# Setup phase reordered: the first group's inputs are loaded, split and transposed among the weight loads, and TensorE starts its steps on a narrower semaphore

A Trainium2 kernel in raw Bass, reviewed for correctness before it was run.

## The reference

~~~python
import numpy as np
import jax
import jax.numpy as jnp
def _softmax(x, axis=-1):
    return jax.nn.softmax(x, axis=axis)
def _gelu(x):
    return jax.nn.gelu(x, approximate=True)
def _silu(x):
    return jax.nn.silu(x)
def _sigmoid(x):
    return jax.nn.sigmoid(x)
def _layernorm(x, axis=-1, eps=1e-05):
    m = jnp.mean(x, axis=axis, keepdims=True)
    v = jnp.var(x, axis=axis, keepdims=True)
    return (x - m) / jnp.sqrt(v + eps)
def _scatter_add(tgt, idx, src, axis=0):
    return tgt.at[idx].add(src)
def _segment_sum(src, seg, n):
    return jax.ops.segment_sum(src, seg, n)
kernel_name = 'mk_adj_resnorm_d2_adj_r2_930bb2'
def setup_inputs(seed: int=0):
    np.random.seed(seed)
    _w = jnp.asarray
    def _rec_inputs():
        import jax
        import jax.numpy as jnp
        _gk = jax.random.key(seed)
        x = -0.0002422 + 1 * jax.random.normal(jax.random.fold_in(_gk, 1), (128, 128, 512), jnp.float32)
        _w = (1.0 + jnp.arange(128, dtype=jnp.float32)) ** (-0.5)
        _w = _w / _w.mean()
        _pij = jnp.clip(0.125 * _w[:, None] * _w[None, :], 0.0, 1.0)
        _a = jax.random.uniform(jax.random.fold_in(_gk, 2), (128, 128, 128)) < _pij
        adj = _a.astype(jnp.int32)
        return (x, adj)
    x, adj = _rec_inputs()
    def _L0_gnn_setup():
        import jax, jax.numpy as jnp
        import numpy as np
        IN_DIM = 512
        OUT_DIM = 512
        BATCH = 128
        NUM_OBJS = 100
        key = jax.random.key(seed)
        k1, k2, k3, k4, k5 = jax.random.split(key, 5)
        stdv = 1.0 / np.sqrt(OUT_DIM)
        feature = jax.random.normal(k1, (BATCH, NUM_OBJS, IN_DIM), dtype=jnp.float32)
        graph = jax.random.randint(k2, (BATCH, NUM_OBJS, NUM_OBJS), 0, 2, dtype=jnp.int32)
        weight = jax.random.uniform(k3, (IN_DIM, OUT_DIM), dtype=jnp.float32, minval=-stdv, maxval=stdv)
        wq = jax.random.uniform(k4, (IN_DIM, OUT_DIM), dtype=jnp.float32, minval=-stdv, maxval=stdv)
        wk = jax.random.uniform(k5, (IN_DIM, OUT_DIM), dtype=jnp.float32, minval=-stdv, maxval=stdv)
        return {'feature': feature, 'graph': graph, 'weight': weight, 'wq': wq, 'wk': wk}
    _L0_gnn_all = _L0_gnn_setup()
    _L0_gnn_in = {k: v for k, v in _L0_gnn_all.items() if k in ('weight', 'wq', 'wk')}
    del _L0_gnn_all
    def _L1_gnn_setup():
        import jax, jax.numpy as jnp
        import numpy as np
        import math
        D_MODEL = 512
        N_HEADS = 16
        D_HEAD = D_MODEL // N_HEADS
        B, S = (4, 1024)
        key = jax.random.key(seed)
        ks = jax.random.split(key, 10)
        x = jax.random.normal(ks[0], (B, S, D_MODEL), dtype=jnp.float32)
        mask = jax.random.randint(ks[1], (B, S, S), 0, 2, dtype=jnp.int32)
        eye = jnp.eye(S, dtype=jnp.int32)[None]
        mask = jnp.maximum(mask, eye)
        std = 1.0 / math.sqrt(D_MODEL)
        Wq = jax.random.normal(ks[2], (D_MODEL, D_MODEL), dtype=jnp.float32) * std
        Wk = jax.random.normal(ks[3], (D_MODEL, D_MODEL), dtype=jnp.float32) * std
        Wv = jax.random.normal(ks[4], (D_MODEL, D_MODEL), dtype=jnp.float32) * std
        Wo = jax.random.normal(ks[5], (D_MODEL, D_MODEL), dtype=jnp.float32) * std
        bq = jnp.zeros((D_MODEL,), dtype=jnp.float32)
        bk = jnp.zeros((D_MODEL,), dtype=jnp.float32)
        bv = jnp.zeros((D_MODEL,), dtype=jnp.float32)
        bo = jnp.zeros((D_MODEL,), dtype=jnp.float32)
        return {'x': x, 'mask': mask, 'Wq': Wq, 'bq': bq, 'Wk': Wk, 'bk': bk, 'Wv': Wv, 'bv': bv, 'Wo': Wo, 'bo': bo}
    _L1_gnn_all = _L1_gnn_setup()
    _L1_gnn_in = {k: v for k, v in _L1_gnn_all.items() if k in ('Wq', 'bq', 'Wk', 'bk', 'Wv', 'bv', 'Wo', 'bo')}
    del _L1_gnn_all
    return {'x': x, 'adj': adj, 'L0_gnn_weight': _L0_gnn_in['weight'], 'L0_gnn_wq': _L0_gnn_in['wq'], 'L0_gnn_wk': _L0_gnn_in['wk'], 'L1_gnn_Wq': _L1_gnn_in['Wq'], 'L1_gnn_bq': _L1_gnn_in['bq'], 'L1_gnn_Wk': _L1_gnn_in['Wk'], 'L1_gnn_bk': _L1_gnn_in['bk'], 'L1_gnn_Wv': _L1_gnn_in['Wv'], 'L1_gnn_bv': _L1_gnn_in['bv'], 'L1_gnn_Wo': _L1_gnn_in['Wo'], 'L1_gnn_bo': _L1_gnn_in['bo']}
def reference(x, adj, L0_gnn_weight, L0_gnn_wq, L0_gnn_wk, L1_gnn_Wq, L1_gnn_bq, L1_gnn_Wk, L1_gnn_bk, L1_gnn_Wv, L1_gnn_bv, L1_gnn_Wo, L1_gnn_bo):
    import jax
    import jax.numpy as jnp
    def _L0_gnn_ref(feature, graph, weight, wq, wk):
        import jax, jax.numpy as jnp
        import numpy as np
        IN_DIM = 512
        OUT_DIM = 512
        BATCH = 128
        NUM_OBJS = 100
        output = jnp.einsum('bni,io->bno', feature, weight)
        q = jnp.einsum('bni,io->bno', feature, wq)
        k = jnp.einsum('bni,io->bno', feature, wk)
        alpha = jnp.einsum('bno,bmo->bnm', q, k)
        alpha = jnp.maximum(alpha, 0.0) * (graph != 0).astype(alpha.dtype)
        alpha = jax.nn.softmax(alpha, axis=1)
        return jnp.einsum('bnm,bmo->bno', alpha, output)
    def _L1_gnn_ref(x, mask, Wq, bq, Wk, bk, Wv, bv, Wo, bo):
        import jax, jax.numpy as jnp
        import numpy as np
        import math
        D_MODEL = 512
        N_HEADS = 16
        D_HEAD = D_MODEL // N_HEADS
        B, S = (4, 1024)
        b, s, _ = x.shape
        scale = 1.0 / math.sqrt(D_HEAD)
        def heads(t):
            return t.reshape(b, s, N_HEADS, D_HEAD).transpose(0, 2, 1, 3)
        q = heads(x @ Wq + bq)
        k = heads(x @ Wk + bk)
        v = heads(x @ Wv + bv)
        scores = jnp.einsum('bhqd,bhkd->bhqk', q, k) * scale
        scores = jnp.where(mask[:, None] == 0, -jnp.inf, scores)
        attn = jax.nn.softmax(scores, axis=-1)
        out = jnp.einsum('bhqk,bhkd->bhqd', attn, v)
        out = out.transpose(0, 2, 1, 3).reshape(b, s, D_MODEL)
        return out @ Wo + bo
    x = _layernorm(x + _L0_gnn_ref(x, adj, L0_gnn_weight, L0_gnn_wq, L0_gnn_wk), axis=-1)
    x = _layernorm(x + _L1_gnn_ref(x, adj, L1_gnn_Wq, L1_gnn_bq, L1_gnn_Wk, L1_gnn_bk, L1_gnn_Wv, L1_gnn_bv, L1_gnn_Wo, L1_gnn_bo), axis=-1)
    return x
_drawn_inputs = setup_inputs
def setup_inputs(seed=0):
    import zlib
    import numpy as np
    out = dict(_drawn_inputs(seed))
    spreads = {'L1_gnn_bq': (0.0, 0.271),
     'L1_gnn_bk': (0.0, 0.8),
     'L1_gnn_bv': (0.0, 0.1),
     'L1_gnn_bo': (0.0, 0.1)}
    factors = {}
    for name, (base, spread) in spreads.items():
        noise = np.random.default_rng([zlib.crc32(name.encode()), seed]).standard_normal(out[name].shape)
        drawn = base * np.exp(spread * noise) if base else spread * noise
        out[name] = jnp.asarray(drawn.astype(out[name].dtype))
    for name, factor in factors.items():
        out[name] = (out[name] * factor).astype(out[name].dtype)
    return out
~~~

## The kernel before

This version passed the check below.

~~~python
from contextlib import ExitStack
import concourse.bass as bass
from concourse import mybir
F32 = mybir.dt.float32
F16 = mybir.dt.float16
I32 = mybir.dt.int32
ALU = mybir.AluOpType
ACT = mybir.ActivationFunctionType
AX_X = mybir.AxisListType.X
P = 128
EPS = 1e-5
HEADS = 16
DH = 32
GB = 4
KT = 4
D = KT * P
TOK = GB * P
QUADS = HEADS // 4
STEPS = GB * QUADS
X_SCALE = 8.0
W_SCALE = 32.0
PROJ = X_SCALE * W_SCALE
ALPHA_UNSCALE = 1.0 / (PROJ * X_SCALE)
P0_SCALE = 1024.0
P1_SCALE = 256.0
SCORE_UNSCALE = float(DH) ** -0.5 / (PROJ * PROJ)
MASKED = 1.0e30
SM_BUFS = 6
P_BUFS = 4
PT_BUFS = 4
PASS = [
    ("q", 2, 1), ("P", 14, 2), ("x_parts", 2, 0), ("k", 2, 1), ("exp", 15, 2), ("o", 2, 2), ("k", 3, 1), ("x_parts", 3, 0),
    ("oT", 2, 2), ("q", 3, 1), ("P", 15, 2), ("o_parts", 2, 2), ("v", 0, 1), ("exp", 0, 1), ("sm", 0, 1), ("S", 0, 1),
    ("sm", 1, 1), ("PV", 12, 2), ("sm", 2, 1), ("sm", 3, 1), ("pT", 0, 1), ("P", 0, 1), ("exp", 1, 1), ("pT", 1, 1),
    ("adjT", 0, 0), ("o", 3, 2), ("PV", 13, 2), ("pT", 2, 1), ("PV", 14, 2), ("v", 1, 1), ("PV", 15, 2), ("residual1", 0, 1),
    ("P", 1, 1), ("exp", 2, 1), ("sm", 4, 1), ("residual1", 1, 1), ("t", 0, 0), ("sm", 5, 1), ("pT", 3, 1), ("exp", 3, 1),
    ("adj01", 0, 0), ("S", 1, 1), ("P", 2, 1), ("t", 1, 0), ("sm", 6, 1), ("o_parts", 3, 2), ("P", 3, 1), ("t", 2, 0),
    ("exp", 4, 1), ("residual1", 2, 1), ("t", 3, 0), ("P", 4, 1), ("exp", 5, 1), ("oT", 3, 2), ("pT", 4, 1), ("sm", 7, 1),
    ("v", 2, 1), ("exp", 6, 1), ("alpha", 0, 0), ("alpha", 1, 0), ("p0", 0, 0), ("PV", 0, 1), ("p0", 1, 0), ("norm1", 1, 2),
    ("fin", 2, 2), ("v", 3, 1), ("PV", 1, 1), ("z", 0, 0), ("PV", 2, 1), ("z", 1, 0), ("S", 2, 1), ("o", 0, 1),
    ("norm1", 2, 2), ("pT", 5, 1), ("pT", 6, 1), ("pT", 7, 1), ("PV", 3, 1), ("oT", 0, 1), ("P", 5, 1), ("z", 2, 0),
    ("o_parts", 0, 1), ("residual1", 3, 1), ("pT", 8, 1), ("yT", 0, 0), ("yT", 1, 0), ("z", 3, 0), ("oT", 1, 1), ("P", 6, 1),
    ("exp", 7, 1), ("sm", 8, 1), ("P", 7, 1), ("fin", 3, 2), ("g", 0, 0), ("g", 1, 0), ("exp", 8, 1), ("P", 8, 1),
    ("yT", 2, 0), ("norm0", 0, 0), ("y_parts", 0, 0), ("g", 2, 0), ("norm0", 1, 0), ("yT", 3, 0), ("norm1", 3, 2),
    ("PV", 4, 1), ("y_parts", 1, 0), ("o", 1, 1), ("pT", 9, 1), ("PV", 5, 1), ("o_parts", 1, 1), ("load", 0, -1),
    ("sm", 9, 1), ("norm0", 2, 0), ("PV", 6, 1), ("PV", 7, 1), ("pT", 10, 1), ("pT", 11, 1), ("g", 3, 0), ("y_parts", 2, 0),
    ("exp", 9, 1), ("sm", 10, 1), ("sm", 11, 1), ("sm", 12, 1), ("xT", 0, -1), ("norm0", 3, 0), ("y_parts", 3, 0),
    ("P", 9, 1), ("fin", 0, 1), ("exp", 10, 1), ("xT", 1, -1), ("P", 10, 1), ("exp", 11, 1), ("sm", 13, 1), ("PV", 8, 1),
    ("S", 3, 1), ("pT", 12, 1), ("sm", 14, 1), ("xT", 2, -1), ("P", 11, 1), ("exp", 12, 1), ("P", 12, 1), ("pT", 13, 1),
    ("norm1", 0, 1), ("fin", 1, 1), ("exp", 13, 1), ("P", 13, 1), ("k", 0, 0), ("q", 0, 0), ("PV", 9, 1), ("x_parts", 0, -1),
    ("pT", 14, 1), ("k", 1, 0), ("mask_size", 0, 0), ("sm", 15, 1), ("x_parts", 1, -1), ("PV", 10, 1), ("xT", 3, -1),
    ("pT", 15, 1), ("mask", 0, 0), ("q", 1, 0), ("exp", 14, 1), ("PV", 11, 1),
]
FRONT_JOBS = ("t", "alpha", "z", "g", "q", "k", "v", "fin")
HI_JOBS = ("t", "z", "q", "k", "v")
def schedule(groups):
    ages = [age for _, _, age in PASS]
    return [(what, k, p - age) for p in range(min(ages), groups + max(ages)) for what, k, age in PASS if 0 <= p - age < groups]
def count(g, per_group, k):
    return g * per_group + k
def graph_layers(nc, x, adj, w0, wq0, wk0, wq, bq, wk, bk, wv, bv, wo, bo, out):
    groups = x.shape[0] // GB
    steps = schedule(groups)
    job_at = {step: n for n, step in enumerate(s for s in steps if s[0] in FRONT_JOBS)}
    hi_at = {step: n for n, step in enumerate(s for s in steps if s[0] in HI_JOBS)}
    x_d = x.rearrange("(g b) n d -> g b n d", b=GB)
    adj_d = adj.rearrange("(g b) n m -> g n b m", b=GB)
    out_d = out.rearrange("(g b) n d -> g b n d", b=GB)
    with ExitStack() as ctx:
        def sb(name, shape, dt=F32):
            return ctx.enter_context(nc.sbuf_tensor(name, shape, dt))
        def ps(name):
            return ctx.enter_context(nc.psum_tensor(name, [P, 512], F32))
        def sem(name):
            return ctx.enter_context(nc.semaphore(name))
        HI, LO = 0, 1
        W_A, W_0, W_Q, W_K, W_V, W_O = (sb(n, [P, 2, KT, D], F16) for n in ("W_A", "W_0", "W_Q", "W_K", "W_V", "W_O"))
        ident = sb("ident", [P, P])
        bqk = sb("bqk", [P, 2, KT])
        bvc = sb("bvc", [P, KT])
        bo_all = sb("bo_all", [P, D])
        mhalf = sb("mhalf", [P, 1])
        mone = sb("mone", [P, 1])
        x_sb = sb("x_sb", [P, GB, D])
        adj_i = sb("adj_i", [P, GB, P], I32)
        adj01 = sb("adj01", [P, GB, P], F16)
        adjT = sb("adjT", [P, GB, P], F16)
        x_p = sb("x_p", [P, GB, 2, D], F16)
        y_p = sb("y_p", [P, GB, 2, D], F16)
        xT = sb("xT", [P, GB, 2, KT, P], F16)
        yT = sb("yT", [P, GB, 2, KT, P], F16)
        bT = sb("bT", [P, 2, KT, TOK], F16)
        e0 = sb("e0", [P, GB, P])
        p0 = sb("p0", [P, 2, GB, P], F16)
        NMAX, NMAXU, SUM, INV, INVP = range(5)
        st0 = sb("st0", [P, 5, GB])
        y_sb = sb("y_sb", [P, GB, D])
        ln0 = sb("ln0", [P, GB, 11])
        qk = sb("qk", [P, 2, 2, 2, KT, TOK], F16)
        keys = sb("keys", [P, 3, GB])
        maskb = sb("maskb", [P, GB, P])
        v_p = sb("v_p", [P, 2, GB, D], F16)
        yb = sb("yb", [P, GB, D])
        sm = sb("sm", [P, SM_BUFS, 4, P])
        nmax = sb("nmax", [P, SM_BUFS, 4])
        e1 = sb("e1", [P, 2, 4, P])
        esum = sb("esum", [P, 2, HEADS])
        einv = sb("einv", [P, HEADS])
        p_p = sb("p_p", [P, P_BUFS, 2, 4 * P], F16)
        pT = sb("pT", [P, PT_BUFS, 2, 4, P], F16)
        o_sb = sb("o_sb", [P, D])
        o_p = sb("o_p", [P, 2, D], F16)
        oT = sb("oT", [P, 2, KT, P], F16)
        z_sb = sb("z_sb", [P, 2, D])
        ln1 = sb("ln1", [P, 2, 11])
        fbank = [ps(f"front{i}") for i in range(3)]
        s_bank = [ps(f"s_bank{i}") for i in range(4)]
        pv_bank = ps("pv_bank")
        w_loaded = [sem(f"w_loaded{n}") for n in range(6)]
        bias_loaded = sem("bias_loaded")
        ident_zero = sem("ident_zero")
        consts_ready = sem("consts_ready")
        turned = sem("turned")
        turned_q = sem("turned_q")
        turned_k = sem("turned_k")
        a_full = sem("a_full")
        w_hi = sem("w_hi")
        bv_ready = sem("bv_ready")
        bias_ready = sem("bias_ready")
        bo_added = sem("bo_added")
        setup_done = sem("setup_done")
        x_loaded = sem("x_loaded")
        adj_loaded = sem("adj_loaded")
        f_full = sem("f_full")
        f_hi = sem("f_hi")
        f_free = sem("f_free")
        adj01_ready = sem("adj01_ready")
        xT_turned = sem("xT_turned")
        adjT_turned = sem("adjT_turned")
        yhi_ready = sem("yhi_ready")
        ylo_ready = sem("ylo_ready")
        yT_turned = sem("yT_turned")
        xhi_ready = sem("xhi_ready")
        xlo_ready = sem("xlo_ready")
        a_max = sem("a_max")
        a_maxu = sem("a_maxu")
        a_exp = sem("a_exp")
        a_inv = sem("a_inv")
        a_invp = sem("a_invp")
        p0hi_ready = sem("p0hi_ready")
        p0_ready = sem("p0_ready")
        bn0 = sem("bn0")
        var0 = sem("var0")
        moments0 = sem("moments0")
        rstd0 = sem("rstd0")
        shift0 = sem("shift0")
        y_ready = sem("y_ready")
        keys_any = sem("keys_any")
        keys_inv = sem("keys_inv")
        keys_big = sem("keys_big")
        mask_ready = sem("mask_ready")
        yb_ready = sem("yb_ready")
        s_full = sem("s_full")
        sm_ready = sem("sm_ready")
        nmax_ready = sem("nmax_ready")
        exp_done = sem("exp_done")
        phi_ready = sem("phi_ready")
        plo_ready = sem("plo_ready")
        pT_turned = [sem(f"pT_turned{n}") for n in range(PT_BUFS)]
        pv_done = sem("pv_done")
        einv_ready = sem("einv_ready")
        o_ready = sem("o_ready")
        ohi_ready = sem("ohi_ready")
        olo_ready = sem("olo_ready")
        oT_turned = sem("oT_turned")
        bn1 = sem("bn1")
        var1 = sem("var1")
        moments1 = sem("moments1")
        rstd1 = sem("rstd1")
        shift1 = sem("shift1")
        out_ready = sem("out_ready")
        out_stored = [sem(f"out_stored{n}") for n in range(2)]
        def wait(eng, s, value):
            if not (isinstance(value, int) and value <= 0):
                eng.wait_ge(s, value)
        def run_steps(step):
            for what, k, g in steps:
                step(what, k, g)
        def jobs_done(g, *job):
            return job_at[(*job, g)] + 1
        def his_done(g, *job):
            return hi_at[(*job, g)] + 1
        def front_bank(g, *job):
            return fbank[job_at[(*job, g)] % len(fbank)]
        def raw(words):
            return words.bitcast(F32).rearrange("p (t o) -> p t o", t=KT)
        raw_q0 = y_sb[:, :, :]
        raw_k0 = yb[:, :, :]
        raw_w = [raw(x_p[:, :, :, :].rearrange("p a b c -> p (a b c)")), raw(v_p[:, :, :, :].rearrange("p a b c -> p (a b c)")),
                 raw(yT[:, :, :, :, :].rearrange("p a b c d -> p (a b c d)")), raw(bT[:, :, :, :].rearrange("p a b c -> p (a b c)"))]
        raw_o = sm[:, 0:4, :, :].rearrange("p a b c -> p a (b c)")
        raw_w.append(raw_o)
        q0T = raw(qk[:, 0, 0, :, :, :].rearrange("p a b c -> p (a b c)"))
        k0T = raw(qk[:, 0, 1, :, :, :].rearrange("p a b c -> p (a b c)"))
        split = [W_0, W_Q, W_K, W_V, W_O]
        setup_bank = fbank + s_bank + [pv_bank]
        bv_all = o_sb[:, :].rearrange("p (t n) -> p t n", t=KT)
        SETUP = 10
        block = ctx.enter_context(nc.Block())
        @block.sync
        def _(sp):
            for n, (dst, w) in enumerate([(raw_q0, wq0), (raw_k0, wk0)]):
                sp.dma_start(dst, w.rearrange("(t p) o -> p t o", p=P)).then_inc(w_loaded[0], 16)
            for n, w in enumerate([w0, wq, wk, wv, wo]):
                sp.dma_start(raw_w[n], w.rearrange("(t p) o -> p t o", p=P)).then_inc(w_loaded[n + 1], 16)
            for dst, b in [(bqk[:, 0, :], bq), (bqk[:, 1, :], bk), (bvc[:, :], bv)]:
                sp.dma_start(dst, b.rearrange("(t p) -> p t", p=P), allow_slow_non_contiguous=True).then_inc(bias_loaded, 16)
            sp.dma_start(bo_all[:, :], bo.rearrange("(a d) -> a d", a=1).to_broadcast([P, D])).then_inc(bias_loaded, 16)
            def step(what, k, g):
                if what == "load":
                    if g:
                        sp.wait_ge(f_free, jobs_done(g - 1, "g", GB - 1))
                    for b in range(GB):
                        sp.dma_start(x_sb[:, b, :], x_d[g][b, :, :]).then_inc(x_loaded, 16)
                    wait(sp, adj01_ready, g)
                    sp.dma_start(adj_i[:, :, :], adj_d[g]).then_inc(adj_loaded, 16)
                elif what == "xT":
                    sp.wait_ge(xlo_ready, count(g, GB, k + 1))
                    sp.dma_start_transpose(xT[:, k, :, :, :].rearrange("p a t n -> p (a t) n"),
                                           x_p[:, k, :, :].rearrange("p a d -> p (a d)")).then_inc(xT_turned, 16)
                elif what == "adjT":
                    sp.wait_ge(adj01_ready, g + 1)
                    sp.dma_start_transpose(adjT[:, :, :], adj01[:, :, :].rearrange("p b m -> p (b m)")).then_inc(adjT_turned, 16)
                elif what == "yT":
                    sp.wait_ge(ylo_ready, count(g, GB, k + 1))
                    if k == 0 and g:
                        for reader in ("q", "k", "v"):
                            sp.wait_ge(f_full, jobs_done(g - 1, reader, KT - 1))
                    sp.dma_start_transpose(yT[:, k, :, :, :].rearrange("p a t n -> p (a t) n"),
                                           y_p[:, k, :, :].rearrange("p a d -> p (a d)")).then_inc(yT_turned, 16)
                elif what == "pT":
                    sp.wait_ge(plo_ready, count(g, STEPS, k + 1))
                    wait(sp, pv_done, count(g, STEPS, k + 1 - PT_BUFS))
                    sp.dma_start_transpose(pT[:, k % PT_BUFS, :, :, :].rearrange("p a h n -> p (a h) n"),
                                           p_p[:, count(g, STEPS, k) % P_BUFS, :, :].rearrange("p a m -> p (a m)")).then_inc(pT_turned[k % PT_BUFS], 16)
                elif what == "oT":
                    sp.wait_ge(olo_ready, count(g, GB, k + 1))
                    if k:
                        sp.wait_ge(f_full, jobs_done(g, "fin", k - 1))
                    elif g:
                        sp.wait_ge(f_full, jobs_done(g - 1, "fin", GB - 1))
                    sp.dma_start_transpose(oT[:, :, :, :].rearrange("p a t n -> p (a t) n"),
                                           o_p[:, :, :].rearrange("p a d -> p (a d)")).then_inc(oT_turned, 16)
                elif what == "norm1":
                    sp.wait_ge(out_ready, count(g, GB, k + 1))
                    sp.dma_start(out_d[g][k, :, :], z_sb[:, k % 2, :]).then_inc(out_stored[k % 2], 16)
            run_steps(step)
            for n in range(2):
                sp.wait_ge(out_stored[n], 16 * groups * GB // 2)
        @block.tensor
        def _(pe):
            def split_product(bank, left, right, k, of, last_inc=None):
                for n, (a, b) in enumerate([(HI, HI), (HI, LO), (LO, HI)]):
                    mm = pe.matmul(bank, left(a), right(b), start=(k == 0 and n == 0), stop=(k == of - 1 and n == 2))
                return mm
            pe.wait_ge(consts_ready, 1)
            pe.wait_ge(w_loaded[0], 32)
            for n, w in enumerate((raw_q0, raw_k0)):
                for o in range(KT):
                    for t in range(KT):
                        mm = pe.transpose(setup_bank[4 * n + o][:, t * P:(t + 1) * P], w[:, t, o * P:(o + 1) * P], ident[:, :])
                    mm.then_inc(turned, 1)
            pe.wait_ge(turned_q, KT)
            pe.wait_ge(turned_k, KT)
            for t in range(KT):
                for o in range(KT):
                    mm = pe.matmul(setup_bank[t][:, :], q0T[:, o, t * P:(t + 1) * P], k0T[:, o, :], start=(o == 0), stop=(o == KT - 1))
                mm.then_inc(a_full, 1)
            pe.wait_ge(bv_ready, KT)
            pe.wait_ge(w_loaded[5], 16)
            for t in range(KT):
                mm = pe.matmul(setup_bank[KT][:, :], bv_all[:, t, :], raw_o[:, t, :], start=(t == 0), stop=(t == KT - 1))
            mm.then_inc(a_full, 1)
            pe.wait_ge(setup_done, SETUP)
            def step(what, k, g):
                def bank_for():
                    wait(pe, f_free, jobs_done(g, what, k) - len(fbank))
                    return front_bank(g, what, k)
                if what == "t":
                    if k == 0:
                        pe.wait_ge(xT_turned, count(g, 16 * GB, 16 * GB))
                    bank = bank_for()
                    for t in range(KT):
                        mm = split_product(bank[:, :], lambda p: W_A[:, p, t, k * P:(k + 1) * P], lambda p: xT[:, :, p, t, :], t, KT)
                    mm.then_inc(f_full, 1)
                elif what == "alpha":
                    if k == 0:
                        pe.wait_ge(f_free, jobs_done(g, "t", KT - 1))
                    bank = bank_for()
                    for n in range(2):
                        b = 2 * k + n
                        tok = slice(b * P, (b + 1) * P)
                        for t in range(KT):
                            mm = split_product(bank[:, n * P:(n + 1) * P], lambda p: xT[:, b, p, t, :], lambda p: bT[:, p, t, tok], t, KT)
                    mm.then_inc(f_full, 1)
                elif what == "z":
                    if k == 0:
                        pe.wait_ge(p0_ready, count(g, GB, GB))
                        pe.wait_ge(xlo_ready, count(g, GB, GB))
                    bank = bank_for()
                    for n in range(GB):
                        mm = split_product(bank[:, n * P:(n + 1) * P], lambda p: x_p[:, n, p, k * P:(k + 1) * P], lambda p: p0[:, p, n, :], 0, 1)
                    mm.then_inc(f_full, 1)
                elif what == "g":
                    if k == 0:
                        pe.wait_ge(f_free, jobs_done(g, "z", KT - 1))
                    bank = bank_for()
                    for t in range(KT):
                        mm = split_product(bank[:, :], lambda p: bT[:, p, t, k * P:(k + 1) * P], lambda p: W_0[:, p, t, :], t, KT)
                    mm.then_inc(f_full, 1)
                elif what in ("q", "k"):
                    if k == 0:
                        pe.wait_ge(yT_turned, count(g, 16 * GB, 16 * GB))
                    bank = bank_for()
                    w = W_Q if what == "q" else W_K
                    for t in range(KT):
                        mm = split_product(bank[:, :], lambda p: w[:, p, t, k * P:(k + 1) * P], lambda p: yT[:, :, p, t, :], t, KT)
                    mm.then_inc(f_full, 1)
                elif what == "v":
                    if k == 0:
                        pe.wait_ge(yT_turned, count(g, 16 * GB, 16 * GB))
                    bank = bank_for()
                    for t in range(KT):
                        mm = split_product(bank[:, :], lambda p: yT[:, k, p, t, :], lambda p: W_V[:, p, t, :], t, KT)
                    mm.then_inc(f_full, 1)
                elif what == "S":
                    if k == 0:
                        for projected in ("q", "k"):
                            pe.wait_ge(f_free, jobs_done(g, projected, KT - 1))
                    wait(pe, sm_ready, count(g, STEPS, 4 * k))
                    tok = slice(k * P, (k + 1) * P)
                    for t in range(KT):
                        for n, (a, b) in enumerate([(HI, HI), (HI, LO), (LO, HI)]):
                            for r in range(4):
                                rows = slice(r * DH, (r + 1) * DH)
                                mm = pe.matmul(s_bank[r][:, t * P:(t + 1) * P], qk[rows, g % 2, 0, a, t, tok],
                                               qk[rows, g % 2, 1, b, t, tok], start=(n == 0), stop=(n == 2))
                    mm.then_inc(s_full, 1)
                elif what == "PV":
                    n, quad = divmod(k, QUADS)
                    if quad == 0:
                        pe.wait_ge(f_free, jobs_done(g, "v", n))
                        wait(pe, o_ready, count(g, GB, n))
                    pe.wait_ge(pT_turned[k % PT_BUFS], 16 * (count(g, STEPS, k) // PT_BUFS + 1))
                    for h in range(4):
                        cols = slice((4 * h + quad) * DH, (4 * h + quad + 1) * DH)
                        mm = split_product(pv_bank[:, cols], lambda p: pT[:, k % PT_BUFS, p, h, :], lambda p: v_p[:, p, n, cols], 0, 1)
                    mm.then_inc(pv_done, 1)
                elif what == "fin":
                    pe.wait_ge(oT_turned, count(g, 16 * GB, 16 * (k + 1)))
                    bank = bank_for()
                    for t in range(KT):
                        mm = split_product(bank[:, :], lambda p: oT[:, p, t, :], lambda p: W_O[:, p, t, :], t, KT)
                    mm.then_inc(f_full, 1)
            run_steps(step)
        @block.scalar
        def _(act):
            for o in range(KT):
                act.wait_ge(turned, KT + o + 1)
                act.activation(k0T[:, o, :], setup_bank[KT + o][:, :], ACT.Copy).then_inc(turned_k, 1)
            for n, w in enumerate(split):
                act.wait_ge(w_loaded[n + 1], 16)
                act.activation(w[:, HI, :, :], raw_w[n], ACT.Copy, scale=W_SCALE).then_inc(w_hi, 1)
            for t in range(KT):
                act.wait_ge(a_full, t + 1)
                act.activation(W_A[:, HI, t, :], setup_bank[t][:, :], ACT.Copy, scale=W_SCALE).then_inc(w_hi, 1)
            act.wait_ge(setup_done, SETUP)
            act.wait_ge(bias_ready, 1)
            def step(what, k, g):
                def front_hi(dst, scale=1.0, bias=None):
                    act.wait_ge(f_full, jobs_done(g, what, k))
                    src = front_bank(g, what, k)[:, :]
                    if bias is None:
                        i = act.activation(dst, src, ACT.Copy, scale=scale)
                    else:
                        i = act.activation(dst, src, ACT.Identity, bias=bias, scale=scale)
                    i.then_inc(f_hi, 1)
                if what == "x_parts":
                    if k == 0:
                        act.wait_ge(x_loaded, count(g, 16 * GB, 16 * GB))
                        if g:
                            act.wait_ge(f_full, jobs_done(g - 1, "z", KT - 1))
                    act.activation(x_p[:, k, HI, :], x_sb[:, k, :], ACT.Copy, scale=X_SCALE).then_inc(xhi_ready, 1)
                elif what == "t":
                    front_hi(bT[:, HI, k, :])
                elif what == "alpha":
                    act.wait_ge(a_maxu, count(g, 2, k + 1))
                    for n in (2 * k, 2 * k + 1):
                        act.activation(e0[:, n, :], e0[:, n, :], ACT.Exp, bias=st0[:, NMAXU, n:n + 1],
                                       scale=ALPHA_UNSCALE, accum_out=st0[:, SUM, n:n + 1]).then_inc(a_exp, 1)
                elif what == "p0":
                    act.wait_ge(a_invp, count(g, 2, k + 1))
                    for n in (2 * k, 2 * k + 1):
                        act.activation(p0[:, HI, n, :], e0[:, n, :], ACT.Copy, scale=st0[:, INVP, n:n + 1]).then_inc(p0hi_ready, 1)
                elif what == "z":
                    front_hi(bT[:, HI, k, :], 1.0 / P0_SCALE)
                elif what == "norm0":
                    act.wait_ge(shift0, count(g, GB, k + 1))
                    act.activation(y_sb[:, k, :], y_sb[:, k, :], ACT.Identity, bias=ln0[:, k, 10:11],
                                   scale=ln0[:, k, 9:10]).then_inc(y_ready, 1)
                elif what == "norm1":
                    act.wait_ge(shift1, count(g, GB, k + 1))
                    act.activation(z_sb[:, k % 2, :], z_sb[:, k % 2, :], ACT.Identity, bias=ln1[:, k % 2, 10:11],
                                   scale=ln1[:, k % 2, 9:10]).then_inc(out_ready, 1)
                elif what == "y_parts":
                    act.wait_ge(y_ready, count(g, GB, k + 1))
                    wait(act, yT_turned, count(g, 16 * GB, 0))
                    act.activation(y_p[:, k, HI, :], y_sb[:, k, :], ACT.Copy).then_inc(yhi_ready, 1)
                elif what in ("q", "k"):
                    n = int(what == "k")
                    if k == 0:
                        wait(act, s_full, count(g - 1, GB, 0))
                    front_hi(qk[:, g % 2, n, HI, k, :], bias=bqk[:, n, k:k + 1])
                elif what == "v":
                    front_hi(v_p[:, HI, k, :])
                elif what == "exp":
                    n, quad = divmod(k, QUADS)
                    act.wait_ge(nmax_ready, count(g, STEPS, k + 1))
                    wait(act, plo_ready, count(g, STEPS, k - 1))
                    if quad == 0:
                        wait(act, einv_ready, count(g, GB, n - 1))
                    for h in range(4):
                        head = 4 * h + quad
                        act.activation(e1[:, k % 2, h, :], sm[:, count(g, STEPS, k) % SM_BUFS, h, :], ACT.Exp,
                                       bias=nmax[:, count(g, STEPS, k) % SM_BUFS, h:h + 1],
                                       accum_out=esum[:, n % 2, head:head + 1]).then_inc(exp_done, 1)
                elif what == "P":
                    act.wait_ge(exp_done, count(g, 4 * STEPS, 4 * (k + 1)))
                    n = count(g, STEPS, k) - P_BUFS
                    if n >= 0:
                        act.wait_ge(pT_turned[n % PT_BUFS], 16 * (n // PT_BUFS + 1))
                    act.activation(p_p[:, count(g, STEPS, k) % P_BUFS, HI, :], e1[:, k % 2, :, :].rearrange("p h m -> p (h m)"),
                                   ACT.Copy, scale=P1_SCALE).then_inc(phi_ready, 1)
                elif what == "o_parts":
                    act.wait_ge(o_ready, count(g, GB, k + 1))
                    wait(act, oT_turned, count(g, 16 * GB, 16 * k))
                    act.activation(o_p[:, HI, :], o_sb[:, :], ACT.Copy).then_inc(ohi_ready, 1)
            run_steps(step)
        @block.vector
        def _(dve):
            def lo_part(dst, src, scale, hi):
                return dve.scalar_tensor_tensor(out=dst, in0=src, scalar=scale, in1=hi, op0=ALU.mult, op1=ALU.subtract)
            def two(parts):
                return parts.rearrange("p a b -> p (a b)")
            for o in range(KT):
                dve.wait_ge(turned, o + 1)
                dve.tensor_copy(q0T[:, o, :], setup_bank[o][:, :]).then_inc(turned_q, 1)
            for n, w in enumerate(split):
                dve.wait_ge(w_hi, n + 1)
                lo_part(two(w[:, LO, :, :]), two(raw_w[n]), W_SCALE, two(w[:, HI, :, :])).then_inc(setup_done, 1)
            dve.wait_ge(bias_loaded, 64)
            dve.wait_ge(consts_ready, 1)
            dve.tensor_scalar(bqk[:, :, :], bqk[:, :, :], PROJ, None, ALU.mult).then_inc(bias_ready, 1)
            for t in range(KT):
                dve.tensor_scalar(bv_all[:, t, :], ident[:, :], 0.0, bvc[:, t:t + 1], ALU.mult, ALU.add).then_inc(bv_ready, 1)
            for t in range(KT):
                dve.wait_ge(w_hi, len(split) + t + 1)
                lo_part(W_A[:, LO, t, :], setup_bank[t][:, :], W_SCALE, W_A[:, HI, t, :]).then_inc(setup_done, 1)
            dve.wait_ge(a_full, KT + 1)
            dve.tensor_tensor(bo_all[:, :], setup_bank[KT][:, :], bo_all[:, :], ALU.add).then_inc(bo_added, 1)
            dve.wait_ge(bo_added, 1)
            dve.tensor_scalar(bo_all[:, :], bo_all[:, :], X_SCALE, None, ALU.mult).then_inc(setup_done, 1)
            dve.wait_ge(setup_done, SETUP)
            def step(what, k, g):
                def front_lo(dst, hi, scale=1.0):
                    dve.wait_ge(f_hi, his_done(g, what, k))
                    lo_part(dst, front_bank(g, what, k)[:, :], scale, hi).then_inc(f_free, 1)
                if what == "adj01":
                    dve.wait_ge(adj_loaded, count(g, 16, 16))
                    wait(dve, mask_ready, count(g, GB, 0))
                    dve.tensor_scalar(adj01[:, :, :], adj_i[:, :, :], 0, None, ALU.not_equal).then_inc(adj01_ready, 1)
                elif what == "x_parts":
                    dve.wait_ge(xhi_ready, count(g, GB, k + 1))
                    lo_part(x_p[:, k, LO, :], x_sb[:, k, :], X_SCALE, x_p[:, k, HI, :]).then_inc(xlo_ready, 1)
                elif what == "t":
                    front_lo(bT[:, LO, k, :], bT[:, HI, k, :])
                elif what == "alpha":
                    pair = slice(2 * k, 2 * k + 2)
                    dve.wait_ge(f_full, jobs_done(g, what, k))
                    dve.wait_ge(adjT_turned, count(g, 16, 16))
                    dve.scalar_tensor_tensor(out=two(e0[:, pair, :]), in0=front_bank(g, what, k)[:, 0:2 * P], scalar=0.0,
                                             in1=two(adjT[:, pair, :]), op0=ALU.max, op1=ALU.mult).then_inc(f_free, 1)
                    dve.wait_ge(f_free, jobs_done(g, what, k))
                    dve.tensor_reduce(st0[:, NMAX, pair], e0[:, pair, :], AX_X, ALU.max, negate=True).then_inc(a_max, 1)
                    dve.wait_ge(a_max, count(g, 2, k + 1))
                    dve.tensor_scalar(st0[:, NMAXU, pair], st0[:, NMAX, pair], ALPHA_UNSCALE, None, ALU.mult).then_inc(a_maxu, 1)
                elif what == "p0":
                    pair = slice(2 * k, 2 * k + 2)
                    dve.wait_ge(a_exp, count(g, GB, 2 * k + 2))
                    dve.reciprocal(st0[:, INV, pair], st0[:, SUM, pair]).then_inc(a_inv, 1)
                    dve.wait_ge(a_inv, count(g, 2, k + 1))
                    dve.tensor_scalar(st0[:, INVP, pair], st0[:, INV, pair], P0_SCALE, None, ALU.mult).then_inc(a_invp, 1)
                    dve.wait_ge(a_invp, count(g, 2, k + 1))
                    for n in (2 * k, 2 * k + 1):
                        dve.wait_ge(p0hi_ready, count(g, GB, n + 1))
                        lo_part(p0[:, LO, n, :], e0[:, n, :], st0[:, INVP, n:n + 1], p0[:, HI, n, :]).then_inc(p0_ready, 1)
                elif what == "mask_size":
                    dve.wait_ge(adj01_ready, count(g, 1, 1))
                    dve.tensor_reduce(keys[:, 0, :], adj01[:, :, :], AX_X, ALU.max).then_inc(keys_any, 1)
                    dve.wait_ge(keys_any, count(g, 1, 1))
                    dve.reciprocal(keys[:, 1, :], keys[:, 0, :]).then_inc(keys_inv, 1)
                    dve.wait_ge(keys_inv, count(g, 1, 1))
                    dve.scalar_tensor_tensor(out=keys[:, 2, :], in0=keys[:, 0, :], scalar=MASKED, in1=keys[:, 1, :],
                                             op0=ALU.mult, op1=ALU.mult).then_inc(keys_big, 1)
                elif what == "mask":
                    dve.wait_ge(keys_big, count(g, 1, 1))
                    wait(dve, sm_ready, count(g, STEPS, 0))
                    for n in range(GB):
                        dve.tensor_scalar(maskb[:, n, :], adj01[:, n, :], 1.0, keys[:, 2, n:n + 1],
                                          ALU.subtract, ALU.mult).then_inc(mask_ready, 1)
                elif what == "z":
                    front_lo(bT[:, LO, k, :], bT[:, HI, k, :], 1.0 / P0_SCALE)
                elif what == "g":
                    dve.wait_ge(f_full, jobs_done(g, what, k))
                    wait(dve, yb_ready, count(g, GB, k + 1 - GB))
                    dve.scalar_tensor_tensor(out=y_sb[:, k, :], in0=front_bank(g, what, k)[:, :], scalar=1.0 / PROJ,
                                             in1=x_sb[:, k, :], op0=ALU.mult, op1=ALU.add).then_inc(f_free, 1)
                    dve.wait_ge(f_free, jobs_done(g, what, k))
                    dve.bn_stats(ln0[:, k, 0:6], y_sb[:, k, :]).then_inc(bn0, 1)
                    dve.wait_ge(bn0, count(g, GB, k + 1))
                    dve.bn_aggr(ln0[:, k, 6:8], ln0[:, k, 0:6]).then_inc(var0, 1)
                elif what in ("q", "k"):
                    n = int(what == "k")
                    dve.wait_ge(f_hi, his_done(g, what, k))
                    dve.scalar_tensor_tensor(out=qk[:, g % 2, n, LO, k, :], in0=front_bank(g, what, k)[:, :],
                                             scalar=bqk[:, n, k:k + 1], in1=qk[:, g % 2, n, HI, k, :],
                                             op0=ALU.add, op1=ALU.subtract).then_inc(f_free, 1)
                elif what == "v":
                    front_lo(v_p[:, LO, k, :], v_p[:, HI, k, :])
                elif what == "sm":
                    n, quad = divmod(k, QUADS)
                    if k == 0:
                        dve.wait_ge(mask_ready, count(g, GB, GB))
                    dve.wait_ge(s_full, count(g, GB, n + 1))
                    wait(dve, exp_done, count(g, 4 * STEPS, 4 * (k + 1 - SM_BUFS)))
                    dve.scalar_tensor_tensor(out=sm[:, count(g, STEPS, k) % SM_BUFS, :, :], in0=s_bank[quad][:, :].rearrange("p (h m) -> p h m", h=4),
                                             scalar=SCORE_UNSCALE, in1=maskb[:, n, :].unsqueeze(1).to_broadcast([P, 4, P]),
                                             op0=ALU.mult, op1=ALU.add).then_inc(sm_ready, 1)
                    dve.wait_ge(sm_ready, count(g, STEPS, k + 1))
                    dve.tensor_reduce(nmax[:, count(g, STEPS, k) % SM_BUFS, :], sm[:, count(g, STEPS, k) % SM_BUFS, :, :], AX_X, ALU.max, negate=True).then_inc(nmax_ready, 1)
                elif what == "P":
                    dve.wait_ge(phi_ready, count(g, STEPS, k + 1))
                    lo_part(p_p[:, count(g, STEPS, k) % P_BUFS, LO, :], e1[:, k % 2, :, :].rearrange("p h m -> p (h m)"), P1_SCALE,
                            p_p[:, count(g, STEPS, k) % P_BUFS, HI, :]).then_inc(plo_ready, 1)
                elif what == "o":
                    dve.wait_ge(exp_done, count(g, 4 * STEPS, HEADS * (k + 1)))
                    wait(dve, o_ready, count(g, GB, k))
                    dve.reciprocal(einv[:, :], esum[:, k % 2, :]).then_inc(einv_ready, 1)
                    dve.wait_ge(einv_ready, count(g, GB, k + 1))
                    dve.wait_ge(pv_done, count(g, STEPS, QUADS * (k + 1)))
                    wait(dve, olo_ready, count(g, GB, k))
                    dve.scalar_tensor_tensor(out=o_sb[:, :].rearrange("p (h d) -> p h d", h=HEADS),
                                             in0=pv_bank[:, :].rearrange("p (h d) -> p h d", h=HEADS),
                                             scalar=X_SCALE / (P1_SCALE * PROJ),
                                             in1=einv[:, :].unsqueeze(2).to_broadcast([P, HEADS, DH]),
                                             op0=ALU.mult, op1=ALU.mult).then_inc(o_ready, 1)
                elif what == "fin":
                    dve.wait_ge(f_full, jobs_done(g, what, k))
                    dve.wait_ge(yb_ready, count(g, GB, k + 1))
                    wait(dve, out_stored[k % 2], count(g, 32, 16 * (k // 2)))
                    dve.scalar_tensor_tensor(out=z_sb[:, k % 2, :], in0=front_bank(g, what, k)[:, :], scalar=X_SCALE / PROJ,
                                             in1=yb[:, k, :], op0=ALU.mult, op1=ALU.add).then_inc(f_free, 1)
                    dve.wait_ge(f_free, jobs_done(g, what, k))
                    dve.bn_stats(ln1[:, k % 2, 0:6], z_sb[:, k % 2, :]).then_inc(bn1, 1)
                    dve.wait_ge(bn1, count(g, GB, k + 1))
                    dve.bn_aggr(ln1[:, k % 2, 6:8], ln1[:, k % 2, 0:6]).then_inc(var1, 1)
            run_steps(step)
        @block.gpsimd
        def _(pool):
            pool.memset(ident[:, :], 0.0).then_inc(ident_zero, 1)
            pool.memset(mhalf[:, :], -0.5).then_inc(ident_zero, 1)
            pool.memset(mone[:, :], -1.0).then_inc(ident_zero, 1)
            pool.wait_ge(ident_zero, 3)
            pool.affine_select(out=ident[:, :], in_=ident[:, :], compare_op=ALU.not_equal, fill=1.0,
                               base=0, pattern=[[-1, P]], channel_multiplier=1).then_inc(consts_ready, 1)
            pool.wait_ge(setup_done, SETUP)
            def step(what, k, g):
                def scale_and_shift(ln, eps, shrink, var_ready, moments, rstd, shift, value):
                    pool.wait_ge(var_ready, value)
                    pool.tensor_scalar(ln[:, 8:9], ln[:, 7:8], eps, shrink, ALU.add, ALU.mult).then_inc(moments, 1)
                    pool.tensor_tensor(ln[:, 10:11], ln[:, 6:7], mone[:, :], ALU.mult).then_inc(moments, 1)
                    pool.wait_ge(moments, 2 * value)
                    pool.tensor_tensor(ln[:, 9:10], ln[:, 8:9], mhalf[:, :], ALU.pow).then_inc(rstd, 1)
                    pool.wait_ge(rstd, value)
                    pool.tensor_tensor(ln[:, 10:11], ln[:, 10:11], ln[:, 9:10], ALU.mult).then_inc(shift, 1)
                if what == "y_parts":
                    pool.wait_ge(yhi_ready, count(g, GB, k + 1))
                    pool.tensor_tensor(y_p[:, k, LO, :], y_sb[:, k, :], y_p[:, k, HI, :], ALU.subtract).then_inc(ylo_ready, 1)
                elif what == "o_parts":
                    pool.wait_ge(ohi_ready, count(g, GB, k + 1))
                    pool.tensor_tensor(o_p[:, LO, :], o_sb[:, :], o_p[:, HI, :], ALU.subtract).then_inc(olo_ready, 1)
                elif what == "g":
                    scale_and_shift(ln0[:, k, :], EPS, 1.0 / X_SCALE ** 2, var0, moments0, rstd0, shift0, count(g, GB, k + 1))
                elif what == "fin":
                    scale_and_shift(ln1[:, k % 2, :], EPS * X_SCALE ** 2, 1.0, var1, moments1, rstd1, shift1, count(g, GB, k + 1))
                elif what == "residual1":
                    pool.wait_ge(y_ready, count(g, GB, k + 1))
                    if g:
                        pool.wait_ge(f_free, jobs_done(g - 1, "fin", k))
                    pool.tensor_tensor(yb[:, k, :], y_sb[:, k, :], bo_all[:, :], ALU.add).then_inc(yb_ready, 1)
            run_steps(step)
_INS = ["x", "adj", "L0_gnn_weight", "L0_gnn_wq", "L0_gnn_wk", "L1_gnn_Wq", "L1_gnn_bq", "L1_gnn_Wk", "L1_gnn_bk",
        "L1_gnn_Wv", "L1_gnn_bv", "L1_gnn_Wo", "L1_gnn_bo"]
def build(nc, shapes):
    args = [nc.dram_tensor(f"in_{n}", shapes[n][0], shapes[n][1], kind="ExternalInput").ap() for n in _INS]
    args.append(nc.dram_tensor("out_x", shapes["x"][0], F32, kind="ExternalOutput").ap())
    graph_layers(nc, *args)
def kernel(**inputs):
    import numpy as _np
    import concourse.bacc as _bacc
    from concourse.bass_utils import run_bass_kernel_spmd as _run
    arrays = {n: _np.ascontiguousarray(inputs[n]) for n in _INS}
    nc = _bacc.Bacc("TRN2", target_bir_lowering=False, num_devices=1)
    build(nc, {n: (a.shape, mybir.dt.from_np(a.dtype)) for n, a in arrays.items()})
    r = _run(nc, [{f"in_{n}": a for n, a in arrays.items()}], core_ids=[0])
    return r.results[0]["out_x"]
~~~

## The change

The change shortens the start of the kernel. Group 0's `x` and `adj` are loaded first, split into high and low parts, and transposed while the weights are still arriving, so the matching steps in the pipeline are skipped for g = 0. The fused query-key matrix `W_A` gets its own semaphores, `a_hi` and `a_ready`. TensorE can then begin the first `t` products once `W_A` is ready, and its explicit wait for `setup_done` stands at the first `g` step. The raw staging area of `w0` moves from `x_p` to `p_p`, because `x_p` is now live during setup.

~~~diff
--- before.py
+++ after.py
@@ -124,8 +124,10 @@
         turned_q = sem("turned_q")
         turned_k = sem("turned_k")
         a_full = sem("a_full")
         w_hi = sem("w_hi")
+        a_hi = sem("a_hi")
+        a_ready = sem("a_ready")
         bv_ready = sem("bv_ready")
         bias_ready = sem("bias_ready")
         bo_added = sem("bo_added")
         setup_done = sem("setup_done")
@@ -195,43 +197,58 @@
         def raw(words):
             return words.bitcast(F32).rearrange("p (t o) -> p t o", t=KT)
         raw_q0 = y_sb[:, :, :]
         raw_k0 = yb[:, :, :]
-        raw_w = [raw(x_p[:, :, :, :].rearrange("p a b c -> p (a b c)")), raw(v_p[:, :, :, :].rearrange("p a b c -> p (a b c)")),
+        raw_w = [raw(p_p[:, :, :, :].rearrange("p a b c -> p (a b c)")), raw(v_p[:, :, :, :].rearrange("p a b c -> p (a b c)")),
                  raw(yT[:, :, :, :, :].rearrange("p a b c d -> p (a b c d)")), raw(bT[:, :, :, :].rearrange("p a b c -> p (a b c)"))]
         raw_o = sm[:, 0:4, :, :].rearrange("p a b c -> p a (b c)")
         raw_w.append(raw_o)
         q0T = raw(qk[:, 0, 0, :, :, :].rearrange("p a b c -> p (a b c)"))
         k0T = raw(qk[:, 0, 1, :, :, :].rearrange("p a b c -> p (a b c)"))
         split = [W_0, W_Q, W_K, W_V, W_O]
         setup_bank = fbank + s_bank + [pv_bank]
         bv_all = o_sb[:, :].rearrange("p (t n) -> p t n", t=KT)
-        SETUP = 10
+        SETUP = 6
+        def load(sp, g):
+            for b in range(GB):
+                sp.dma_start(x_sb[:, b, :], x_d[g][b, :, :]).then_inc(x_loaded, 16)
+            wait(sp, adj01_ready, g)
+            sp.dma_start(adj_i[:, :, :], adj_d[g]).then_inc(adj_loaded, 16)
+        def x_hi(act, k):
+            act.activation(x_p[:, k, HI, :], x_sb[:, k, :], ACT.Copy, scale=X_SCALE).then_inc(xhi_ready, 1)
+        def turn_x(sp, k, g):
+            sp.wait_ge(xlo_ready, count(g, GB, k + 1))
+            sp.dma_start_transpose(xT[:, k, :, :, :].rearrange("p a t n -> p (a t) n"),
+                                   x_p[:, k, :, :].rearrange("p a d -> p (a d)")).then_inc(xT_turned, 16)
+        def turn_adj(sp, g):
+            sp.wait_ge(adj01_ready, g + 1)
+            sp.dma_start_transpose(adjT[:, :, :], adj01[:, :, :].rearrange("p b m -> p (b m)")).then_inc(adjT_turned, 16)
         block = ctx.enter_context(nc.Block())
         @block.sync
         def _(sp):
+            load(sp, 0)
             for n, (dst, w) in enumerate([(raw_q0, wq0), (raw_k0, wk0)]):
                 sp.dma_start(dst, w.rearrange("(t p) o -> p t o", p=P)).then_inc(w_loaded[0], 16)
             for n, w in enumerate([w0, wq, wk, wv, wo]):
                 sp.dma_start(raw_w[n], w.rearrange("(t p) o -> p t o", p=P)).then_inc(w_loaded[n + 1], 16)
+                if n == 2:
+                    for k in range(GB):
+                        turn_x(sp, k, 0)
+                    turn_adj(sp, 0)
             for dst, b in [(bqk[:, 0, :], bq), (bqk[:, 1, :], bk), (bvc[:, :], bv)]:
                 sp.dma_start(dst, b.rearrange("(t p) -> p t", p=P), allow_slow_non_contiguous=True).then_inc(bias_loaded, 16)
             sp.dma_start(bo_all[:, :], bo.rearrange("(a d) -> a d", a=1).to_broadcast([P, D])).then_inc(bias_loaded, 16)
             def step(what, k, g):
                 if what == "load":
                     if g:
                         sp.wait_ge(f_free, jobs_done(g - 1, "g", GB - 1))
-                    for b in range(GB):
-                        sp.dma_start(x_sb[:, b, :], x_d[g][b, :, :]).then_inc(x_loaded, 16)
-                    wait(sp, adj01_ready, g)
-                    sp.dma_start(adj_i[:, :, :], adj_d[g]).then_inc(adj_loaded, 16)
+                        load(sp, g)
                 elif what == "xT":
-                    sp.wait_ge(xlo_ready, count(g, GB, k + 1))
-                    sp.dma_start_transpose(xT[:, k, :, :, :].rearrange("p a t n -> p (a t) n"),
-                                           x_p[:, k, :, :].rearrange("p a d -> p (a d)")).then_inc(xT_turned, 16)
+                    if g:
+                        turn_x(sp, k, g)
                 elif what == "adjT":
-                    sp.wait_ge(adj01_ready, g + 1)
-                    sp.dma_start_transpose(adjT[:, :, :], adj01[:, :, :].rearrange("p b m -> p (b m)")).then_inc(adjT_turned, 16)
+                    if g:
+                        turn_adj(sp, g)
                 elif what == "yT":
                     sp.wait_ge(ylo_ready, count(g, GB, k + 1))
                     if k == 0 and g:
                         for reader in ("q", "k", "v"):
@@ -280,9 +297,9 @@
             pe.wait_ge(w_loaded[5], 16)
             for t in range(KT):
                 mm = pe.matmul(setup_bank[KT][:, :], bv_all[:, t, :], raw_o[:, t, :], start=(t == 0), stop=(t == KT - 1))
             mm.then_inc(a_full, 1)
-            pe.wait_ge(setup_done, SETUP)
+            pe.wait_ge(a_ready, KT)
             def step(what, k, g):
                 def bank_for():
                     wait(pe, f_free, jobs_done(g, what, k) - len(fbank))
                     return front_bank(g, what, k)
@@ -313,8 +330,10 @@
                     mm.then_inc(f_full, 1)
                 elif what == "g":
                     if k == 0:
                         pe.wait_ge(f_free, jobs_done(g, "z", KT - 1))
+                        if g == 0:
+                            pe.wait_ge(setup_done, SETUP)
                     bank = bank_for()
                     for t in range(KT):
                         mm = split_product(bank[:, :], lambda p: bT[:, p, t, k * P:(k + 1) * P], lambda p: W_0[:, p, t, :], t, KT)
                     mm.then_inc(f_full, 1)
@@ -364,17 +383,21 @@
                     mm.then_inc(f_full, 1)
             run_steps(step)
         @block.scalar
         def _(act):
+            act.wait_ge(x_loaded, 16 * GB)
+            for k in range(GB):
+                x_hi(act, k)
             for o in range(KT):
                 act.wait_ge(turned, KT + o + 1)
                 act.activation(k0T[:, o, :], setup_bank[KT + o][:, :], ACT.Copy).then_inc(turned_k, 1)
             for n, w in enumerate(split):
+                if n == 2:
+                    for t in range(KT):
+                        act.wait_ge(a_full, t + 1)
+                        act.activation(W_A[:, HI, t, :], setup_bank[t][:, :], ACT.Copy, scale=W_SCALE).then_inc(a_hi, 1)
                 act.wait_ge(w_loaded[n + 1], 16)
                 act.activation(w[:, HI, :, :], raw_w[n], ACT.Copy, scale=W_SCALE).then_inc(w_hi, 1)
-            for t in range(KT):
-                act.wait_ge(a_full, t + 1)
-                act.activation(W_A[:, HI, t, :], setup_bank[t][:, :], ACT.Copy, scale=W_SCALE).then_inc(w_hi, 1)
             act.wait_ge(setup_done, SETUP)
             act.wait_ge(bias_ready, 1)
             def step(what, k, g):
                 def front_hi(dst, scale=1.0, bias=None):
@@ -385,13 +408,13 @@
                     else:
                         i = act.activation(dst, src, ACT.Identity, bias=bias, scale=scale)
                     i.then_inc(f_hi, 1)
                 if what == "x_parts":
-                    if k == 0:
-                        act.wait_ge(x_loaded, count(g, 16 * GB, 16 * GB))
-                        if g:
+                    if g:
+                        if k == 0:
+                            act.wait_ge(x_loaded, count(g, 16 * GB, 16 * GB))
                             act.wait_ge(f_full, jobs_done(g - 1, "z", KT - 1))
-                    act.activation(x_p[:, k, HI, :], x_sb[:, k, :], ACT.Copy, scale=X_SCALE).then_inc(xhi_ready, 1)
+                        x_hi(act, k)
                 elif what == "t":
                     front_hi(bT[:, HI, k, :])
                 elif what == "alpha":
                     act.wait_ge(a_maxu, count(g, 2, k + 1))
@@ -451,22 +474,33 @@
             def lo_part(dst, src, scale, hi):
                 return dve.scalar_tensor_tensor(out=dst, in0=src, scalar=scale, in1=hi, op0=ALU.mult, op1=ALU.subtract)
             def two(parts):
                 return parts.rearrange("p a b -> p (a b)")
+            def x_lo(k, g):
+                dve.wait_ge(xhi_ready, count(g, GB, k + 1))
+                lo_part(x_p[:, k, LO, :], x_sb[:, k, :], X_SCALE, x_p[:, k, HI, :]).then_inc(xlo_ready, 1)
+            def adj_to_01(g):
+                dve.wait_ge(adj_loaded, count(g, 16, 16))
+                wait(dve, mask_ready, count(g, GB, 0))
+                dve.tensor_scalar(adj01[:, :, :], adj_i[:, :, :], 0, None, ALU.not_equal).then_inc(adj01_ready, 1)
+            for k in range(GB):
+                x_lo(k, 0)
+            adj_to_01(0)
             for o in range(KT):
                 dve.wait_ge(turned, o + 1)
                 dve.tensor_copy(q0T[:, o, :], setup_bank[o][:, :]).then_inc(turned_q, 1)
-            for n, w in enumerate(split):
-                dve.wait_ge(w_hi, n + 1)
-                lo_part(two(w[:, LO, :, :]), two(raw_w[n]), W_SCALE, two(w[:, HI, :, :])).then_inc(setup_done, 1)
             dve.wait_ge(bias_loaded, 64)
             dve.wait_ge(consts_ready, 1)
             dve.tensor_scalar(bqk[:, :, :], bqk[:, :, :], PROJ, None, ALU.mult).then_inc(bias_ready, 1)
             for t in range(KT):
                 dve.tensor_scalar(bv_all[:, t, :], ident[:, :], 0.0, bvc[:, t:t + 1], ALU.mult, ALU.add).then_inc(bv_ready, 1)
-            for t in range(KT):
-                dve.wait_ge(w_hi, len(split) + t + 1)
-                lo_part(W_A[:, LO, t, :], setup_bank[t][:, :], W_SCALE, W_A[:, HI, t, :]).then_inc(setup_done, 1)
+            for n, w in enumerate(split):
+                if n == 2:
+                    for t in range(KT):
+                        dve.wait_ge(a_hi, t + 1)
+                        lo_part(W_A[:, LO, t, :], setup_bank[t][:, :], W_SCALE, W_A[:, HI, t, :]).then_inc(a_ready, 1)
+                dve.wait_ge(w_hi, n + 1)
+                lo_part(two(w[:, LO, :, :]), two(raw_w[n]), W_SCALE, two(w[:, HI, :, :])).then_inc(setup_done, 1)
             dve.wait_ge(a_full, KT + 1)
             dve.tensor_tensor(bo_all[:, :], setup_bank[KT][:, :], bo_all[:, :], ALU.add).then_inc(bo_added, 1)
             dve.wait_ge(bo_added, 1)
             dve.tensor_scalar(bo_all[:, :], bo_all[:, :], X_SCALE, None, ALU.mult).then_inc(setup_done, 1)
@@ -475,14 +509,13 @@
                 def front_lo(dst, hi, scale=1.0):
                     dve.wait_ge(f_hi, his_done(g, what, k))
                     lo_part(dst, front_bank(g, what, k)[:, :], scale, hi).then_inc(f_free, 1)
                 if what == "adj01":
-                    dve.wait_ge(adj_loaded, count(g, 16, 16))
-                    wait(dve, mask_ready, count(g, GB, 0))
-                    dve.tensor_scalar(adj01[:, :, :], adj_i[:, :, :], 0, None, ALU.not_equal).then_inc(adj01_ready, 1)
+                    if g:
+                        adj_to_01(g)
                 elif what == "x_parts":
-                    dve.wait_ge(xhi_ready, count(g, GB, k + 1))
-                    lo_part(x_p[:, k, LO, :], x_sb[:, k, :], X_SCALE, x_p[:, k, HI, :]).then_inc(xlo_ready, 1)
+                    if g:
+                        x_lo(k, g)
                 elif what == "t":
                     front_lo(bT[:, LO, k, :], bT[:, HI, k, :])
                 elif what == "alpha":
                     pair = slice(2 * k, 2 * k + 2)
~~~

## The check

The check is the build for the chip, then a run in the instruction-level simulator with its race detector on. The run must end, and the outputs must be finite and agree with the reference within bounds. The ways it can end:

A. it passes
B. a data race: two accesses to the same memory (SBUF, PSUM or DRAM) that nothing orders, a PSUM bank conflict among them
C. a semaphore race: a wait that different increments can meet, or an increment or clear that is not ordered with a wait and can change what the wait sees
D. deadlock or hang: instructions wait on each other for ever, whether the build finds the cycle, the simulator stops, or the run times out
E. NaN or inf turns up in an output or on the way
F. wrong values: finite, but they differ from the reference by more than the check allows
G. a read of memory that was never written or still holds another tile's data, or an access out of bounds
H. the build refuses the kernel: no space, an operand or instruction that the hardware rules do not allow, or a check of the builder such as low-precision accumulation
I. the chip stops the program with an error

## The review, before the run

**Staging aliases.** `x_p` is now written during setup, so it may not hold raw weights. `raw_w[0]` moves to `p_p`, which has 4·2·512 = 4096 fp16 words per partition. That is 2048 fp32, exactly KT·D.
- `p_p` is next written by ACT's `P` step, after `act.wait_ge(setup_done, SETUP)`.
- `bT` (raw wv) and `v_p` (raw wq) are first rewritten by ACT after the same wait.
- `yT` (raw wk) is rewritten by a transpose that waits for `ylo_ready`. Pool raises that only after its own `setup_done` wait.
- `sm` (raw wo) is rewritten by DVE after `dve.wait_ge(a_full, KT + 1)`, so the bias matmul has finished reading it.
- `x_sb`, `adj_i`, `xT`, `adjT`, `x_p` and `adj01`, the buffers of the early work, alias nothing used in setup.

**TensorE's early start (the place that deserves the least trust).** `pe.wait_ge(a_ready, KT)` replaces the full setup wait.
- The first three `t` jobs take no `f_free` wait, since their targets are −2, −1 and 0. They overwrite `fbank[0..2]`, which are `setup_bank[0..2]`.
- The last readers of those banks are ACT's `W_A` high copies and DVE's low parts. DVE waits `a_hi` at t + 1 and then raises `a_ready`, so a value of 4 covers both readers of all four banks and both halves of `W_A`.
- The fourth job waits for `f_free` ≥ 1, which only a pipeline step can raise.
- `setup_bank[4]` is `s_bank[1]`, which DVE still reads for `bo_all` while `t` runs. It is a different bank, and `S` comes after the `g` step, which waits for `setup_done`.

**Weights read later.** `W_0` is first read in `g`, where `pe.wait_ge(setup_done, SETUP)` stands at k = 0, g = 0. In `PASS`, the age-0 `g` entries precede the first `k` and `q`. `v` and `fin` come in later passes. Program order on TensorE therefore covers `W_Q`, `W_K`, `W_V` and `W_O`.

**Counts.**
- `setup_done` gets 5 split increments plus one for `bo_all`, which is 6 = `SETUP`.
- `w_hi` gets 5 and the largest wait is 5. `a_hi` and `a_ready` get 4 each.
- `x_loaded` reaches 64 from four DMAs, and ACT waits for all 64. `xhi_ready` and `xlo_ready` reach 4. `xT_turned` reaches 64 and `adjT_turned` 16.
- The loop's `load`, `xT`, `adjT`, `x_parts` and `adj01` branches all act only `if g:`. Nothing is counted twice, and later groups keep their formulas.

**Deadlock.**
- SP waits for `xlo_ready` and `adj01_ready` before it issues wv, wo and the biases.
- These come from DVE's first instructions, which need ACT's first instructions and the x and adj loads. SP has already issued those loads.
- DVE then needs `turned` (TensorE, from wq0 and wk0, already issued) and `bias_loaded` 64, which SP reaches without further waits.
- TensorE's bias matmul needs `bv_ready`, which DVE now raises before the splits, and `w_loaded[5]`. It stands before the `a_ready` wait, so DVE's `a_full` ≥ 5 is met.
- ACT waits for `a_full` before its third split. That needs `turned_q` and `turned_k`, both produced earlier. There is no cycle.

**Reuse across groups.**
- Group 1's x load still waits for group 0's last `g` in `f_free`, and ACT and DVE have read `x_sb` by then.
- ACT overwrites `x_p` after the last `z` in `f_full`. That follows `t` on TensorE, and `t` waited for every transpose that reads `x_p`.
- `adj01` for group 1 waits for `mask_ready`. DVE has already passed `adjT_turned` in `alpha`.

**DMA transposes.** All are issued from SP, so there is one transposing stream. The Trainium skill's DMA page says a transpose beside ordinary DMAs needs nothing more.

**Initialisation, build and numerics.** Shapes, dtypes and scales are those of the earlier version, only called from helpers. SBUF use is unchanged and two semaphores are added. `load` and `turn_x` use `wait` and `count`, both defined earlier. The arithmetic is the same, so the outputs should agree as before.

Chances: A 92%, B 3%, C 1%, D 2%, E 0.3%, F 0.7%, G 0.5%, H 0.4%, I 0.1%.

Forecast: A

## The result

The version passed the check. It also gave the right result on a Trainium2 chip.

## Which parts matter

Each of these was run through the same check:

- the change without its part at lines 223 to 284 (from `for b in range(GB):`) of the kernel before: failed with a data race ("RaceCondition: Single-core race (core 0) / WRITE(xT) without proper synchronization with prior op WRITE(xT) that updates xT_turned to 16, but this WRITE only waited on xT_turned >= 0. Both are SDMA packets (numbered per (queue, engine) ring, over the whole run, in the order their producers registered them): prior is packets on HWDGE queue of SP (qSPDynamicHW) engines 0,1,2,3,4,5,6,7,8,9,10,11,12,13,14,15 (#10 on engine 0); current is packets on HWDGE queue of SP (qSPDynamicHW) engines 0,1,2,3,4,5,6,7,8,9,10,11,12,13,14,15 (#26 on engine 0): the two DMAs ")
- the change without its part at lines 458 to 484 (from `for n, w in enumerate(split):`) of the kernel before: deadlocked ("DeadlockException: Deadlock detected! / simulate(): machine quiescent with 11 timeline(s) still parked — deadlock: /   core 0 I-30099: parked on SemWait { wait: SyncWait { sync_type: semaphore, id: 119, ant_name: Some("setup_done"), wait_mode: sem_ge_imm, wait_value: Some(6), wait_reg: None }, receive_overhead_ns: 4 }")

## Why

**Group 0's work is issued once.** Setup calls `load(sp, 0)`, `turn_x(sp, k, 0)`, `turn_adj(sp, 0)`, `x_hi(act, k)`, `x_lo(k, 0)` and `adj_to_01(0)`. The matching steps act only under `if g:`. The first left-out run restores the unguarded SP branches (and TensorE's old `setup_done` wait), and it shows the point for SP; the guards on ACT and DVE were not tried alone.

In that run SP loads and transposes group 0 twice. The second transpose waits only for `xlo_ready`, whose value is long met, so nothing orders it after the first write of `xT`. That is the race the tool reports.

The packet numbers fit if each DMA takes one number from 0. Four x loads, adj, wq0, wk0, w0, wq and wk take 0 to 9, so the first transpose is #10. Three more x transposes, adjT, wv, wo, four bias loads and the repeated load of five DMAs take 11 to 25, so the repeat is #26. The repeated load of `x_sb` is no such race, because SP has by then waited for `xlo_ready` 4, which follows every read of `x_sb` so far.

**The `W_A` counts moved on both sides.** ACT raises `a_hi` four times and `w_hi` five times. DVE waits `dve.wait_ge(a_hi, t + 1)` and `dve.wait_ge(w_hi, n + 1)`, and raises `setup_done` 5 + 1 = 6 times.

The second left-out run restores DVE's old order and counts (and its unguarded `adj01` and `x_parts` steps, which by code order it does not reach). DVE does its five splits, so `setup_done` stands at 5. Later in its code it waits at `dve.wait_ge(w_hi, len(split) + t + 1)`, that is for 6. ACT has by then raised its five `w_hi`, and its next wait is `act.wait_ge(setup_done, SETUP)`. DVE waits for a sixth `w_hi` that no code raises, and ACT waits for the sixth `setup_done` that only DVE could raise. The printed message, a park on `setup_done` for 6, fits this.

**TensorE's early start.** `pe.wait_ge(a_ready, KT)` lets the first `t` jobs overwrite `fbank[0..2]` without an `f_free` wait (targets −2, −1, 0). DVE raises `a_ready` after its own read of each bank, and that read follows ACT's through `a_hi`. All readers of the first four setup banks are therefore done, and both halves of `W_A` are written. A wait for fewer than 4 would leave a bank or a slice of `W_A` open; not run.

The fourth `t` job waits for `f_free` ≥ 1. DVE raises that only after its own `dve.wait_ge(setup_done, SETUP)`, so by code order TensorE is already behind the whole setup from there. The added `pe.wait_ge(setup_done, SETUP)` at the first `g` looks like a second guard; leaving it out was not run.

**Staging.** `raw_w[0]` left `x_p` for `p_p`, which has the same 4096 fp16 words per partition and is first rewritten after ACT's setup wait. In `x_p`, the load of w0 and ACT's `x_hi` would write the same bytes with nothing between them; not run.

**Shared DMA semaphores.** The Trainium skill's page "DMA: Bandwidth & Descriptors" warns that with several DMAs in flight on one semaphore, a partial count does not show that a given one has landed. Here the waits ask for the whole sum: 64 on `x_loaded`, 32 on `w_loaded[0]`, 64 on `xT_turned`.

**Not settled.** Neither left-out part isolates a single line. DVE's new order of bias work before the splits appears to serve speed only, and was not tried alone. No timing is shown.

## On a chip

The stated chip result was right, so the question is closed for that run; nothing shown covers other runs or timings. The silent corruption of two transposing streams that the Trainium skill describes under "DMA: Bandwidth & Descriptors" does not arise here, because the code issues every DMA transpose from SP.

## The review in hindsight

The forecast was right. The deciding step was to take `pe.wait_ge(a_ready, KT)` as the weakest place, compute the `f_free` targets "−2, −1 and 0", and close both readers of the reused banks through `a_hi` and then `a_ready`.

Two of its other checks match what the left-out runs show. "Nothing is counted twice" rests on the `if g:` guards, and dropping SP's guards gave the `xT` race. The count of 5 on `w_hi`, 4 on `a_hi` and 6 on `setup_done` is what broke when only DVE's side went back to the old numbers.

One argument was sound but could have gone a step further. It noted that the fourth job waits for `f_free` ≥ 1, "which only a pipeline step can raise", but then let the `setup_done` wait in `g` carry the order for `W_0` and for `S`. DVE's pipeline steps all stand behind its own `setup_done` wait, so the `f_free` wait already carries that order. The conclusion does not change.

## What to carry to other kernels

When the first trip of a loop is hoisted into a prologue, check that every engine skips that trip in the loop: a repeated producer can find its wait already met, and the second write may then be unordered with the first. When increments move from one semaphore to a new one, recount every wait on the old one, since a single engine left on the old numbers can stop the program. When a start barrier is narrowed, list the memory the early work overwrites and show that the new wait covers every last reader, and check that every write the early work reads is covered too.
